# A change to a kernel

A Trainium2 kernel in Tile for eight cores. Each change is traced through the code before it is run; then its result is given, and at the end why.

## The inputs

From the reference program:

~~~python
kernel_name = 'mk_xattn_ffn_d1_seqx_r4_4c352e'
~~~

The reference program's inputs, by name, type and shape, before any split over the cores:

~~~text
x: bfloat16 [4, 512, 512]
ctx_1024: bfloat16 [4, 512, 256]
L0_xattn_Wq: bfloat16 [128, 256]
L0_xattn_bq: bfloat16 [128]
L0_xattn_Wk: bfloat16 [128, 256]
L0_xattn_bk: bfloat16 [128]
L0_ffn_W_up: bfloat16 [512, 512]
L0_ffn_W_down: bfloat16 [512, 512]
L0_ffn_W_gate: bfloat16 [8, 512]
L0_ffn_W_expert: bfloat16 [512, 512]
~~~

## The kernel

This version passes the check below.

~~~python
import concourse.bass as bass
import concourse.tile as tile
from concourse import mybir
from concourse.libnrt import (
    PhysicalAddress,
    get_dma_mask_from_physical,
    logical_to_physical_core_id,
)
BF = mybir.dt.bfloat16
F32 = mybir.dt.float32
ACTF = mybir.ActivationFunctionType
ALU = mybir.AluOpType
AX = mybir.AxisListType
ENG = mybir.EngineType
EPS = 1e-5
def input_shard_spec():
    return {
        "x": (("core_a", "core_b"), "hbm", None),
        "ctx_1024": (("core_a", "core_b"), None, None),
    }
def kernel(tc, ins, outs):
    nc = tc.nc
    ins = {k: v[tuple(slice(None) for _ in v.shape)] for k, v in ins.items()}
    x, ctx = ins["x"], ins["ctx_1024"]
    wq, wk = ins["L0_xattn_Wq"], ins["L0_xattn_Wk"]
    bq, bk = ins["L0_xattn_bq"], ins["L0_xattn_bk"]
    w_up, w_down = ins["L0_ffn_W_up"], ins["L0_ffn_W_down"]
    w_gate, w_exp = ins["L0_ffn_W_gate"], ins["L0_ffn_W_expert"]
    out = outs[0][:, :, :]
    with (
        tc.sbuf_pool(name="work", bufs=1) as wp,
        tc.psum_pool(name="ps_tp", bufs=1) as ptp,
        tc.psum_pool(name="ps_mm", bufs=3) as pmm,
    ):
        PIECES = [(0, 0, 256), (0, 256, 256), (1, 0, 256), (1, 256, 256)]
        recv = [wp.tile([128, 8, n], BF, name=f"recv{i}") for i, (_, _, n) in enumerate(PIECES)]
        osb = wp.tile([128, 2, 512], BF, name="osb")
        ctx_s = wp.tile([128, 4, 256], BF, name="ctx_s")
        ctx_v = ctx[0].rearrange("(t p) c -> p t c", p=128)
        wqk_s = wp.tile([128, 2, 256], BF, name="wqk_s")
        bqk_r = wp.tile([1, 2, 128], BF, name="bqk_r")
        x_s = wp.tile([128, 2, 512], BF, name="x_s")
        wup_s = wp.tile([128, 4, 512], BF, name="wup_s")
        wdn_s = wp.tile([128, 4, 512], BF, name="wdn_s")
        wex_s = wp.tile([128, 4, 512], BF, name="wex_s")
        wg_s = wp.tile([8, 512], BF, name="wg_s")
        ident = wp.tile([128, 128], BF, name="ident")
        warm = wp.tile([128, 512], BF, name="warm")
        nones = wp.tile([128, 128], BF, name="nones")
        one = wp.tile([1, 1], BF, name="one")
        epst = wp.tile([128, 1], F32, name="epst")
        with tc.collective(
            replica_groups=[list(range(8))], shared_outs=[r[:] for r in recv], sems=2 * len(PIECES)
        ) as cc:
          with tc.manual_schedule(engines={ENG.PE, ENG.DVE, ENG.Activation, ENG.Pool}):
            nc.sync.dma_start(out=ctx_s[:, 0:2, :], in_=ctx_v[:, 0:2, :])
            nc.sync.dma_start(out=ctx_s[:, 2:4, :], in_=ctx_v[:, 2:4, :])
            nc.sync.dma_start(out=wqk_s[:, 0, :], in_=wq)
            nc.sync.dma_start(out=wqk_s[:, 1, :], in_=wk)
            nc.sync.dma_start(out=x_s[:], in_=x[0].rearrange("(t p) d -> p t d", p=128))
            nc.sync.dma_start(out=bqk_r[:, 0, :], in_=bq.rearrange("(o p) -> o p", o=1))
            nc.sync.dma_start(out=bqk_r[:, 1, :], in_=bk.rearrange("(o p) -> o p", o=1))
            nc.sync.dma_start(out=wup_s[:], in_=w_up.rearrange("(t p) d -> p t d", p=128))
            nc.sync.dma_start(out=wdn_s[:], in_=w_down.rearrange("(t p) d -> p t d", p=128))
            nc.sync.dma_start(out=wex_s[:], in_=w_exp.rearrange("(t p) d -> p t d", p=128))
            nc.sync.dma_start(out=wg_s[:], in_=w_gate)
            nc.scalar.preload_act_table_set("natural_log_exp_and_others")
            nc.vector.memset(warm[:], 0.0)
            nc.vector.memset(nones[:], -1.0 / 512.0)
            nc.vector.memset(one[:], 1.0)
            nc.vector.memset(epst[:], EPS)
            nc.gpsimd.memset(ident[:], 0.0)
            nc.gpsimd.affine_select(
                out=ident[:], in_=ident[:], compare_op=ALU.not_equal,
                fill=1.0, base=0, pattern=[[-1, 128]], channel_multiplier=1,
            )
            idn = ident[:]
            def fill(n):
                wps = pmm.tile([128, 512], F32, name="wps", tag="mm")
                for i in range(n):
                    nc.tensor.matmul(wps[:], lhsT=warm[:, 0:128], rhs=warm[:], start=True, stop=True)
            fill(4)
            ctxT = wp.tile([128, 2, 512], BF, name="ctxT")
            ctxT_p = [ptp.tile([128, 512], BF, name="ctxT_p", tag="ab"[i]) for i in range(2)]
            wqkT_p = ptp.tile([128, 2, 2, 128], BF, name="wqkT_p", tag="c")
            wqkT = wp.tile([128, 2, 2, 128], BF, name="wqkT")
            for t in range(4):
                for cb in range(2):
                    nc.tensor.transpose(ctxT_p[cb][:, t * 128:(t + 1) * 128],
                                        ctx_s[:, t, cb * 128:(cb + 1) * 128], idn)
            for w in range(2):
                for cb in range(2):
                    nc.tensor.transpose(wqkT_p[:, w, cb, :], wqk_s[:, w, cb * 128:(cb + 1) * 128], idn)
            nc.vector.tensor_copy(ctxT[:, 0, :], ctxT_p[0][:])
            nc.scalar.copy(ctxT[:, 1, :], ctxT_p[1][:])
            nc.vector.tensor_copy(wqkT[:], wqkT_p[:])
            fill(1)
            b_p = ptp.tile([128, 2], F32, name="b_p", tag="sm")
            bqk = wp.tile([128, 2], F32, name="bqk")
            st6 = wp.tile([128, 2, 6], F32, name="st6")
            mv = wp.tile([128, 2, 2], F32, name="mv")
            ln1 = wp.tile([128, 2], F32, name="ln1")
            r1 = wp.tile([128, 2], F32, name="r1")
            xn = wp.tile([128, 2, 512], BF, name="xn")
            QT = wp.tile([128, 512], BF, name="QT")
            KT = wp.tile([128, 512], BF, name="KT")
            def proj(w, h, pool, tag):
                p = pool.tile([128, 256], F32, name="qk_p", tag=tag)
                for cb in range(2):
                    nc.tensor.matmul(p[:], lhsT=wqkT[:, w, cb, :], rhs=ctxT[:, cb, h * 256:(h + 1) * 256],
                                     start=cb == 0, stop=cb == 1)
                return p
            for w in range(2):
                nc.tensor.matmul(b_p[:, w:w + 1], lhsT=bqk_r[:, w, :], rhs=one[:],
                                 start=w == 0, stop=w == 1, skip_group_check=True)
            k0 = proj(1, 0, ptp, "d")
            k1 = proj(1, 1, pmm, "mm")
            q0 = proj(0, 0, pmm, "mm")
            q1 = proj(0, 1, pmm, "mm")
            nc.vector.bn_stats(st6[:, 0, :], x_s[:, 0, :])
            nc.vector.tensor_copy(bqk[:], b_p[:])
            nc.vector.tensor_scalar(KT[:, 0:256], k0[:], bqk[:, 1:2], None, op0=ALU.add)
            nc.scalar.activation(KT[:, 256:512], k1[:], ACTF.Identity, bias=bqk[:, 1:2])
            nc.vector.tensor_scalar(QT[:, 0:256], q0[:], bqk[:, 0:1], None, op0=ALU.add)
            nc.scalar.activation(QT[:, 256:512], q1[:], ACTF.Identity, bias=bqk[:, 0:1])
            nc.vector.bn_stats(st6[:, 1, :], x_s[:, 1, :])
            for t in range(2):
                nc.vector.bn_aggr(mv[:, t, :], st6[:, t, :])
            PT = wp.tile([128, 4, 4, 128], BF, name="PT")
            e_ps, pes, rss = {}, {}, {}
            def qk(q):
                e_ps[q] = pmm.tile([128, 512], F32, name="e_p", tag="mm")
                nc.tensor.matmul(e_ps[q][:], lhsT=QT[:, q * 128:(q + 1) * 128], rhs=KT[:], start=True, stop=True)
            def rowmax_exp(q):
                nmax = wp.tile([128, 1], F32, name="nmax", bufs=4)
                nc.vector.reduce_max(nmax[:], e_ps[q][:], axis=AX.X, negate=True)
                pes[q] = wp.tile([128, 512], BF, name="pe", bufs=4)
                rss[q] = wp.tile([128, 1], F32, name="ssum", bufs=4)
                nc.scalar.activation(pes[q][:], e_ps[q][:], ACTF.Exp, bias=nmax[:], accum_out=rss[q][:])
            def p_tr(q, p):
                for nb in range(4):
                    nc.tensor.transpose(p[:, nb, :], pes[q][:, nb * 128:(nb + 1) * 128], idn)
            xnT = wp.tile([128, 4, 256], BF, name="xnT")
            xsT = wp.tile([128, 4, 256], BF, name="xsT")
            def xT(src, name):
                p = ptp.tile([128, 4, 256], BF, name=name, tag="a")
                for kb in range(4):
                    for t in range(2):
                        nc.tensor.transpose(p[:, kb, t * 128:(t + 1) * 128], src[:, t, kb * 128:(kb + 1) * 128], idn)
                return p
            wupT = wp.tile([128, 4, 512], BF, name="wupT")
            wdnT = wp.tile([128, 4, 512], BF, name="wdnT")
            def wT(ws, h, tag):
                p = ptp.tile([128, 2, 512], BF, name="wT_p", tag=tag)
                for j in range(2):
                    for ot in range(4):
                        nc.tensor.transpose(p[:, j, ot * 128:(ot + 1) * 128],
                                            ws[:, ot, (h * 2 + j) * 128:(h * 2 + j + 1) * 128], idn)
                return p
            x1T = wp.tile([128, 4, 256], BF, name="x1T")
            x1c = wp.tile([128, 4, 256], BF, name="x1c")
            mub = wp.tile([128, 256], BF, name="mub")
            xps = {}
            def attn(q):
                xps[q] = pmm.tile([128, 256], F32, name="x1_ps", tag="mm")
                for nb in range(4):
                    nc.tensor.matmul(xps[q][:], lhsT=PT[:, q, nb, :], rhs=xnT[:, nb, :], start=nb == 0, stop=nb == 3)
            def resid(q):
                rs = wp.tile([128, 1], F32, name="rs", bufs=4)
                nc.vector.reciprocal(rs[:], rss[q][:])
                nc.vector.scalar_tensor_tensor(x1T[:, q, :], xps[q][:], rs[:], xsT[:, q, :],
                                               op0=ALU.mult, op1=ALU.add)
            def negmean(q):
                nc.tensor.matmul(mu_p[:], lhsT=nones[:], rhs=x1T[:, q, :], start=q == 0, stop=q == 3)
            xsT_p = xT(x_s, "xsT_p")
            nc.scalar.copy(xsT[:], xsT_p[:])
            qk(0)
            qk(1)
            nc.scalar.activation(ln1[:], mv[:, :, 1], ACTF.Ln, bias=epst[:])
            nc.scalar.activation(r1[:], ln1[:], ACTF.Exp, scale=-0.5)
            rowmax_exp(0)
            qk(2)
            wup0 = wT(wup_s, 0, "b")
            rowmax_exp(1)
            for t in range(2):
                nc.vector.tensor_scalar(xn[:, t, :], x_s[:, t, :], mv[:, t, 0:1], r1[:, t:t + 1],
                                        op0=ALU.subtract, op1=ALU.mult)
            pt0 = ptp.tile([128, 4, 128], BF, name="pt0", tag="c")
            p_tr(0, pt0)
            qk(3)
            xnT_p = xT(xn, "xnT_p")
            pt1 = ptp.tile([128, 4, 128], BF, name="pt1", tag="sm")
            p_tr(1, pt1)
            nc.scalar.copy(PT[:, 0, :, :], pt0[:])
            rowmax_exp(2)
            wup1 = wT(wup_s, 1, "d")
            rowmax_exp(3)
            nc.vector.tensor_copy(xnT[:], xnT_p[:])
            nc.vector.tensor_copy(PT[:, 1, :, :], pt1[:])
            pt2 = ptp.tile([128, 4, 128], BF, name="pt2", tag="c")
            p_tr(2, pt2)
            nc.scalar.copy(PT[:, 2, :, :], pt2[:])
            attn(0)
            pt3 = ptp.tile([128, 4, 128], BF, name="pt3", tag="sm")
            p_tr(3, pt3)
            nc.scalar.copy(PT[:, 3, :, :], pt3[:])
            resid(0)
            attn(1)
            nc.scalar.copy(wupT[:, 0:2, :], wup0[:])
            resid(1)
            attn(2)
            resid(2)
            attn(3)
            nc.scalar.copy(wupT[:, 2:4, :], wup1[:])
            wgT_p = ptp.tile([128, 4, 8], BF, name="wgT_p", tag="c")
            for kb in range(4):
                nc.tensor.transpose(wgT_p[:, kb, :], wg_s[:, kb * 128:(kb + 1) * 128], ident[0:8, 0:8])
            wgT = wp.tile([128, 4, 8], BF, name="wgT")
            nc.vector.tensor_copy(wgT[:], wgT_p[:])
            mu_p = ptp.tile([128, 256], F32, name="mu_p", tag="sm")
            x1_p = ptp.tile([128, 2, 512], BF, name="x1_p", tag="a")
            def x1_tr(q):
                for t in range(2):
                    nc.tensor.transpose(x1_p[:, t, q * 128:(q + 1) * 128], x1T[:, q, t * 128:(t + 1) * 128], idn)
            for q in range(2):
                negmean(q)
                x1_tr(q)
            wdn0 = wT(wdn_s, 0, "b")
            nc.scalar.copy(wdnT[:, 0:2, :], wdn0[:])
            negmean(2)
            x1_tr(2)
            resid(3)
            negmean(3)
            x1_tr(3)
            nc.vector.tensor_tensor(x1c[:, :, 0:128], x1T[:, :, 0:128],
                                    mu_p[:, 0:128].unsqueeze(1).to_broadcast([128, 4, 128]), op=ALU.add)
            wdn1 = wT(wdn_s, 1, "d")
            nc.scalar.copy(mub[:, 128:256], mu_p[:, 128:256])
            g = wp.tile([128, 2, 4, 128], BF, name="g")
            x1s = wp.tile([128, 2, 512], BF, name="x1s")
            t1 = wp.tile([128, 2, 512], F32, name="t1")
            s6 = wp.tile([128, 2, 6], F32, name="s6")
            m2 = wp.tile([128, 2, 2], F32, name="m2")
            l2 = wp.tile([128, 2], F32, name="l2")
            r2 = wp.tile([128, 2], F32, name="r2")
            top = wp.tile([128, 2, 8], F32, name="top")
            df = wp.tile([128, 2, 2], F32, name="df")
            pr = wp.tile([128, 2, 2], F32, name="pr")
            prs = wp.tile([128, 2], F32, name="prs")
            pri = wp.tile([128, 2], F32, name="pri")
            rw = wp.tile([128, 2, 2], F32, name="rw")
            rws = wp.tile([128, 2], F32, name="rws")
            sc = wp.tile([128, 2], F32, name="sc")
            def ln2(t):
                nc.vector.bn_stats(s6[:, t, :], x1_p[:, t, :])
                nc.vector.bn_aggr(m2[:, t, :], s6[:, t, :])
                nc.scalar.activation(l2[:, t:t + 1], m2[:, t, 1:2], ACTF.Ln, bias=epst[:])
                nc.scalar.activation(r2[:, t:t + 1], l2[:, t:t + 1], ACTF.Exp, scale=-0.5)
            def gate_logits(t):
                lg_p = ptp.tile([128, 8], F32, name="lg_p", tag="c")
                for kb in range(4):
                    nc.tensor.matmul(lg_p[:], lhsT=x1c[:, kb, t * 128:(t + 1) * 128], rhs=wgT[:, kb, :],
                                     start=kb == 0, stop=kb == 3)
                nc.vector.max(top[:, t, :], lg_p[:])
                nc.vector.tensor_scalar(df[:, t, :], top[:, t, 0:2], top[:, t, 0:1], None, op0=ALU.subtract)
                nc.scalar.activation(pr[:, t, :], df[:, t, :], ACTF.Exp, scale=r2[:, t:t + 1],
                                     accum_out=prs[:, t:t + 1])
            def gate_weights(t):
                nc.vector.reciprocal(pri[:, t:t + 1], prs[:, t:t + 1])
                nc.vector.tensor_scalar(rw[:, t, :], pr[:, t, :], pri[:, t:t + 1], 0.0, op0=ALU.mult, op1=ALU.add,
                                        accum_out=rws[:, t:t + 1])
                nc.vector.tensor_tensor(sc[:, t:t + 1], rws[:, t:t + 1], r2[:, t:t + 1], op=ALU.mult)
            def up(t):
                lt = slice(t * 128, (t + 1) * 128)
                z_p = pmm.tile([128, 4, 128], F32, name="z_p", tag="mm")
                for ob in range(4):
                    for kb in range(4):
                        nc.tensor.matmul(z_p[:, ob, :], lhsT=wupT[:, kb, ob * 128:(ob + 1) * 128],
                                         rhs=x1c[:, kb, lt], start=kb == 0, stop=kb == 3)
                nc.scalar.activation(g[:, t, :, :], z_p[:], ACTF.Relu)
            ex_ps, dn_ps = {}, {}
            def expert(i):
                t, c0, n = PIECES[i]
                ex_ps[i] = pmm.tile([128, n], F32, name="ex_p", tag="mm")
                for kb in range(4):
                    nc.tensor.matmul(ex_ps[i][:], lhsT=x1c[:, kb, t * 128:(t + 1) * 128], rhs=wex_s[:, kb, c0:c0 + n],
                                     start=kb == 0, stop=kb == 3)
            def down(i):
                t, c0, n = PIECES[i]
                dn_ps[i] = ptp.tile([128, n], F32, name="dn_p", tag=("sm", "d")[i % 2])
                for kb in range(4):
                    nc.tensor.matmul(dn_ps[i][:], lhsT=g[:, t, kb, :], rhs=wdnT[:, kb, c0:c0 + n],
                                     start=kb == 0, stop=kb == 3)
            def add_expert(i):
                t, c0, n = PIECES[i]
                nc.vector.scalar_tensor_tensor(t1[:, t, c0:c0 + n], ex_ps[i][:], sc[:, t:t + 1], x1s[:, t, c0:c0 + n],
                                               op0=ALU.mult, op1=ALU.add)
            def add_shared(i):
                t, c0, n = PIECES[i]
                nc.vector.scalar_tensor_tensor(osb[:, t, c0:c0 + n], dn_ps[i][:], r2[:, t:t + 1], t1[:, t, c0:c0 + n],
                                               op0=ALU.mult, op1=ALU.add)
            ln2(0)
            gate_logits(0)
            nc.scalar.copy(x1s[:, 0, :], x1_p[:, 0, :])
            nc.vector.tensor_tensor(x1c[:, :, 128:256], x1T[:, :, 128:256],
                                    mub[:, 128:256].unsqueeze(1).to_broadcast([128, 4, 128]), op=ALU.add)
            nc.vector.tensor_copy(wdnT[:, 2:4, :], wdn1[:])
            up(0)
            gate_weights(0)
            expert(0)
            ln2(1)
            down(0)
            add_expert(0)
            expert(1)
            add_shared(0)
            gate_logits(1)
            down(1)
            add_expert(1)
            gate_weights(1)
            add_shared(1)
            nc.scalar.copy(x1s[:, 1, :], x1_p[:, 1, :])
            up(1)
            expert(2)
            down(2)
            add_expert(2)
            add_shared(2)
            expert(3)
            add_expert(3)
            down(3)
            add_shared(3)
          out_v = out.rearrange("b s d -> (b s) d").rearrange("(r t p) d -> p r t d", r=8, t=2)
          def mask_of(rank, arm):
              chip0 = arm.logical - arm.logical % 8
              src = logical_to_physical_core_id(chip0 + rank, arm.node_id_4)
              dst = logical_to_physical_core_id(chip0, arm.node_id_4)
              return get_dma_mask_from_physical(src, dst), PhysicalAddress.from_phys(dst, node_id=arm.node_id_4)
          def lanes(rank, arm):
              return bin(mask_of(rank, arm)[0]).count("1")
          for arm in tc.SwitchCoreId([ENG.Pool, ENG.SP, ENG.Activation], n=256):
              rank = arm.logical % 8
              if rank == 0:
                  cc.wait_entry_barrier(synchronizes=[r[:] for r in recv])
                  groups = [[r for r in range(1, 8) if (lanes(r, arm) == 16) == near] for near in (True, False)]
                  for i, (t, c0, n) in enumerate(PIECES):
                      nc.sync.dma_start(out=out_v[:, 0, t, c0:c0 + n], in_=osb[:, t, c0:c0 + n])
                      for k, group in enumerate(groups):
                          if not group:
                              continue
                          queue = (nc.sync, nc.scalar)[k]
                          cc.wait_inc(cc.sems[2 * i + k], sum(lanes(r, arm) for r in group),
                                      acquire=[recv[i][:, r, :] for r in group])
                          runs = []
                          for r in group:
                              if runs and runs[-1][1] == r:
                                  runs[-1][1] = r + 1
                              else:
                                  runs.append([r, r + 1])
                          for a, b in runs:
                              queue.dma_start(out=out_v[:, a:b, t, c0:c0 + n], in_=recv[i][:, a:b, :])
              else:
                  mask, pa = mask_of(rank, arm)
                  k = 0 if lanes(rank, arm) == 16 else 1
                  for i, (t, c0, n) in enumerate(PIECES):
                      cc.remote_dma(recv[i][:, rank, :], osb[:, t, c0:c0 + n], remote_sem=cc.sems[2 * i + k],
                                    pid=pa.pnc, routing_id=pa.rid, dma_engine_mask=mask)
~~~

## The check

Each version is built for the chip and then run in the instruction-level simulator with its race detector on. The run must end, and the outputs must be finite and agree with the reference within bounds. A version can fail by a data race, a semaphore race, a deadlock, NaN or inf, wrong values, a read of memory that it has not written, or a refusal by the build. The simulator fills memory that was never written with NaN and refuses most reads of bytes that still belong to an earlier tile. Tile gives a tile its slot at its first write; tiles of one tag take their slots in the order in which the code first writes them, while other ready work may be reordered; a deadlock over slots is found when the kernel is built. The race detector takes semaphore waits and drains, with what follows from them, as order. Queue order serves between TensorE's matmuls and transposes, except in the row-tile case below; on another engine it does not order a compute instruction's write after an earlier compute instruction's read, whatever the distance. It also counts as data races, when nothing orders them, two engines on one PSUM bank and 32-partition quadrant, reads included; two matmuls from different row tiles of one tiling mode into one bank and quadrant; and two Pool instructions in which different Q7 cores both read or both write the same 16 partitions, the cores being counted from each operand's start partition. A wait on an engine's compute instruction covers its earlier compute instructions. Most reads of SBUF or PSUM bytes last written under another tensor's name are refused, padding included.

## Change 1, to the kernel above

~~~diff
--- before.py
+++ after.py
@@ -60,10 +60,10 @@
             nc.sync.dma_start(out=x_s[:], in_=x[0].rearrange("(t p) d -> p t d", p=128))
             nc.sync.dma_start(out=bqk_r[:, 0, :], in_=bq.rearrange("(o p) -> o p", o=1))
             nc.sync.dma_start(out=bqk_r[:, 1, :], in_=bk.rearrange("(o p) -> o p", o=1))
+            nc.sync.dma_start(out=wg_s[:], in_=w_gate)
             nc.sync.dma_start(out=wup_s[:], in_=w_up.rearrange("(t p) d -> p t d", p=128))
             nc.sync.dma_start(out=wdn_s[:], in_=w_down.rearrange("(t p) d -> p t d", p=128))
             nc.sync.dma_start(out=wex_s[:], in_=w_exp.rearrange("(t p) d -> p t d", p=128))
-            nc.sync.dma_start(out=wg_s[:], in_=w_gate)
             nc.scalar.preload_act_table_set("natural_log_exp_and_others")
             nc.vector.memset(warm[:], 0.0)
             nc.vector.memset(nones[:], -1.0 / 512.0)
@@ -82,20 +82,22 @@
             fill(4)
             ctxT = wp.tile([128, 2, 512], BF, name="ctxT")
             ctxT_p = [ptp.tile([128, 512], BF, name="ctxT_p", tag="ab"[i]) for i in range(2)]
-            wqkT_p = ptp.tile([128, 2, 2, 128], BF, name="wqkT_p", tag="c")
+            wkT_p = ptp.tile([128, 2, 128], BF, name="wkT_p", tag="c")
+            wqT_p = ptp.tile([128, 2, 128], BF, name="wqT_p", tag="sm")
             wqkT = wp.tile([128, 2, 2, 128], BF, name="wqkT")
             for t in range(4):
                 for cb in range(2):
                     nc.tensor.transpose(ctxT_p[cb][:, t * 128:(t + 1) * 128],
                                         ctx_s[:, t, cb * 128:(cb + 1) * 128], idn)
-            for w in range(2):
+            for w, p in ((1, wkT_p), (0, wqT_p)):
                 for cb in range(2):
-                    nc.tensor.transpose(wqkT_p[:, w, cb, :], wqk_s[:, w, cb * 128:(cb + 1) * 128], idn)
+                    nc.tensor.transpose(p[:, cb, :], wqk_s[:, w, cb * 128:(cb + 1) * 128], idn)
             nc.vector.tensor_copy(ctxT[:, 0, :], ctxT_p[0][:])
             nc.scalar.copy(ctxT[:, 1, :], ctxT_p[1][:])
-            nc.vector.tensor_copy(wqkT[:], wqkT_p[:])
+            nc.vector.tensor_copy(wqkT[:, 1], wkT_p[:])
+            nc.scalar.copy(wqkT[:, 0], wqT_p[:])
             fill(1)
-            b_p = ptp.tile([128, 2], F32, name="b_p", tag="sm")
+            b_p = ptp.tile([128, 2], F32, name="b_p", tag="d")
             bqk = wp.tile([128, 2], F32, name="bqk")
             st6 = wp.tile([128, 2, 6], F32, name="st6")
             mv = wp.tile([128, 2, 2], F32, name="mv")
@@ -110,20 +112,20 @@
                     nc.tensor.matmul(p[:], lhsT=wqkT[:, w, cb, :], rhs=ctxT[:, cb, h * 256:(h + 1) * 256],
                                      start=cb == 0, stop=cb == 1)
                 return p
+            k0 = proj(1, 0, pmm, "mm")
             for w in range(2):
                 nc.tensor.matmul(b_p[:, w:w + 1], lhsT=bqk_r[:, w, :], rhs=one[:],
                                  start=w == 0, stop=w == 1, skip_group_check=True)
-            k0 = proj(1, 0, ptp, "d")
+            q0 = proj(0, 0, pmm, "mm")
             k1 = proj(1, 1, pmm, "mm")
-            q0 = proj(0, 0, pmm, "mm")
-            q1 = proj(0, 1, pmm, "mm")
+            q1 = proj(0, 1, ptp, "c")
             nc.vector.bn_stats(st6[:, 0, :], x_s[:, 0, :])
             nc.vector.tensor_copy(bqk[:], b_p[:])
-            nc.vector.tensor_scalar(KT[:, 0:256], k0[:], bqk[:, 1:2], None, op0=ALU.add)
+            nc.scalar.activation(KT[:, 0:256], k0[:], ACTF.Identity, bias=bqk[:, 1:2])
             nc.scalar.activation(KT[:, 256:512], k1[:], ACTF.Identity, bias=bqk[:, 1:2])
+            nc.vector.bn_stats(st6[:, 1, :], x_s[:, 1, :])
             nc.vector.tensor_scalar(QT[:, 0:256], q0[:], bqk[:, 0:1], None, op0=ALU.add)
             nc.scalar.activation(QT[:, 256:512], q1[:], ACTF.Identity, bias=bqk[:, 0:1])
-            nc.vector.bn_stats(st6[:, 1, :], x_s[:, 1, :])
             for t in range(2):
                 nc.vector.bn_aggr(mv[:, t, :], st6[:, t, :])
             PT = wp.tile([128, 4, 4, 128], BF, name="PT")
@@ -140,7 +142,7 @@
             def p_tr(q, p):
                 for nb in range(4):
                     nc.tensor.transpose(p[:, nb, :], pes[q][:, nb * 128:(nb + 1) * 128], idn)
-            xnT = wp.tile([128, 4, 256], BF, name="xnT")
+            xnT = wp.tile([128, 2, 4, 128], BF, name="xnT")
             xsT = wp.tile([128, 4, 256], BF, name="xsT")
             def xT(src, name):
                 p = ptp.tile([128, 4, 256], BF, name=name, tag="a")
@@ -161,81 +163,97 @@
             x1c = wp.tile([128, 4, 256], BF, name="x1c")
             mub = wp.tile([128, 256], BF, name="mub")
             xps = {}
-            def attn(q):
-                xps[q] = pmm.tile([128, 256], F32, name="x1_ps", tag="mm")
+            xb_p = []
+            def attn(q, t):
+                if t == 0:
+                    xps[q] = pmm.tile([128, 128], F32, name="x1_ps", tag="mm")
+                    o = xps[q][:]
+                else:
+                    if q == 0:
+                        xb_p.append(ptp.tile([128, 4, 128], F32, name="xb_p", tag="c"))
+                    o = xb_p[0][:, q, :]
                 for nb in range(4):
-                    nc.tensor.matmul(xps[q][:], lhsT=PT[:, q, nb, :], rhs=xnT[:, nb, :], start=nb == 0, stop=nb == 3)
-            def resid(q):
-                rs = wp.tile([128, 1], F32, name="rs", bufs=4)
-                nc.vector.reciprocal(rs[:], rss[q][:])
-                nc.vector.scalar_tensor_tensor(x1T[:, q, :], xps[q][:], rs[:], xsT[:, q, :],
+                    nc.tensor.matmul(o, lhsT=PT[:, q, nb, :], rhs=xnT[:, t, nb, :], start=nb == 0, stop=nb == 3)
+            rs = wp.tile([128, 4], F32, name="rs")
+            def resid(q, t):
+                src = xps[q][:] if t == 0 else xb_p[0][:, q, :]
+                lt = slice(t * 128, (t + 1) * 128)
+                if t == 0:
+                    nc.vector.reciprocal(rs[:, q:q + 1], rss[q][:])
+                nc.vector.scalar_tensor_tensor(x1T[:, q, lt], src, rs[:, q:q + 1], xsT[:, q, lt],
                                                op0=ALU.mult, op1=ALU.add)
-            def negmean(q):
-                nc.tensor.matmul(mu_p[:], lhsT=nones[:], rhs=x1T[:, q, :], start=q == 0, stop=q == 3)
+            def negmean(t, q):
+                lt = slice(t * 128, (t + 1) * 128)
+                nc.tensor.matmul(mu_p[:, lt], lhsT=nones[:], rhs=x1T[:, q, lt], start=q == 0, stop=q == 3)
             xsT_p = xT(x_s, "xsT_p")
-            nc.scalar.copy(xsT[:], xsT_p[:])
             qk(0)
             qk(1)
             nc.scalar.activation(ln1[:], mv[:, :, 1], ACTF.Ln, bias=epst[:])
             nc.scalar.activation(r1[:], ln1[:], ACTF.Exp, scale=-0.5)
+            nc.scalar.copy(xsT[:], xsT_p[:])
+            nc.gpsimd.tensor_scalar(xn[:, 1, :], x_s[:, 1, :], mv[:, 1, 0:1], r1[:, 1:2],
+                                    op0=ALU.subtract, op1=ALU.mult)
             rowmax_exp(0)
             qk(2)
+            wgT_p = ptp.tile([128, 4, 8], BF, name="wgT_p", tag="sm")
+            for kb in range(4):
+                nc.tensor.transpose(wgT_p[:, kb, :], wg_s[:, kb * 128:(kb + 1) * 128], ident[0:8, 0:8])
+            wgT = wp.tile([128, 4, 8], BF, name="wgT")
             wup0 = wT(wup_s, 0, "b")
             rowmax_exp(1)
-            for t in range(2):
-                nc.vector.tensor_scalar(xn[:, t, :], x_s[:, t, :], mv[:, t, 0:1], r1[:, t:t + 1],
-                                        op0=ALU.subtract, op1=ALU.mult)
+            nc.vector.tensor_scalar(xn[:, 0, :], x_s[:, 0, :], mv[:, 0, 0:1], r1[:, 0:1],
+                                    op0=ALU.subtract, op1=ALU.mult)
+            nc.vector.tensor_copy(wgT[:], wgT_p[:])
+            rowmax_exp(2)
+            qk(3)
             pt0 = ptp.tile([128, 4, 128], BF, name="pt0", tag="c")
             p_tr(0, pt0)
-            qk(3)
-            xnT_p = xT(xn, "xnT_p")
+            rowmax_exp(3)
+            xnT_p = ptp.tile([128, 2, 4, 128], BF, name="xnT_p", tag="a")
+            def xn_tr(t):
+                for nb in range(4):
+                    nc.tensor.transpose(xnT_p[:, t, nb, :], xn[:, t, nb * 128:(nb + 1) * 128], idn)
+            xn_tr(0)
             pt1 = ptp.tile([128, 4, 128], BF, name="pt1", tag="sm")
             p_tr(1, pt1)
-            nc.scalar.copy(PT[:, 0, :, :], pt0[:])
-            rowmax_exp(2)
+            xn_tr(1)
+            nc.vector.tensor_copy(PT[:, 0, :, :], pt0[:])
+            nc.vector.tensor_copy(PT[:, 1, :, :], pt1[:])
             wup1 = wT(wup_s, 1, "d")
-            rowmax_exp(3)
-            nc.vector.tensor_copy(xnT[:], xnT_p[:])
-            nc.vector.tensor_copy(PT[:, 1, :, :], pt1[:])
             pt2 = ptp.tile([128, 4, 128], BF, name="pt2", tag="c")
             p_tr(2, pt2)
             nc.scalar.copy(PT[:, 2, :, :], pt2[:])
-            attn(0)
+            for t in range(2):
+                nc.vector.tensor_copy(xnT[:, t], xnT_p[:, t])
             pt3 = ptp.tile([128, 4, 128], BF, name="pt3", tag="sm")
             p_tr(3, pt3)
             nc.scalar.copy(PT[:, 3, :, :], pt3[:])
-            resid(0)
-            attn(1)
+            attn(0, 0)
+            resid(0, 0)
+            attn(1, 0)
+            resid(1, 0)
             nc.scalar.copy(wupT[:, 0:2, :], wup0[:])
-            resid(1)
-            attn(2)
-            resid(2)
-            attn(3)
+            attn(2, 0)
+            resid(2, 0)
+            attn(3, 0)
+            resid(3, 0)
             nc.scalar.copy(wupT[:, 2:4, :], wup1[:])
-            wgT_p = ptp.tile([128, 4, 8], BF, name="wgT_p", tag="c")
-            for kb in range(4):
-                nc.tensor.transpose(wgT_p[:, kb, :], wg_s[:, kb * 128:(kb + 1) * 128], ident[0:8, 0:8])
-            wgT = wp.tile([128, 4, 8], BF, name="wgT")
-            nc.vector.tensor_copy(wgT[:], wgT_p[:])
-            mu_p = ptp.tile([128, 256], F32, name="mu_p", tag="sm")
+            attn(0, 1)
+            attn(1, 1)
+            mu_p = ptp.tile([128, 272], F32, name="mu_p", tag="sm")
             x1_p = ptp.tile([128, 2, 512], BF, name="x1_p", tag="a")
-            def x1_tr(q):
-                for t in range(2):
-                    nc.tensor.transpose(x1_p[:, t, q * 128:(q + 1) * 128], x1T[:, q, t * 128:(t + 1) * 128], idn)
-            for q in range(2):
-                negmean(q)
-                x1_tr(q)
+            def x1_tr(t, q):
+                nc.tensor.transpose(x1_p[:, t, q * 128:(q + 1) * 128], x1T[:, q, t * 128:(t + 1) * 128], idn)
+            for q in range(4):
+                negmean(0, q)
+            for q in range(4):
+                x1_tr(0, q)
+            nc.vector.tensor_tensor(x1c[:, :, 0:128], x1T[:, :, 0:128],
+                                    mu_p[:, 0:128].unsqueeze(1).to_broadcast([128, 4, 128]), op=ALU.add)
+            attn(2, 1)
+            attn(3, 1)
             wdn0 = wT(wdn_s, 0, "b")
             nc.scalar.copy(wdnT[:, 0:2, :], wdn0[:])
-            negmean(2)
-            x1_tr(2)
-            resid(3)
-            negmean(3)
-            x1_tr(3)
-            nc.vector.tensor_tensor(x1c[:, :, 0:128], x1T[:, :, 0:128],
-                                    mu_p[:, 0:128].unsqueeze(1).to_broadcast([128, 4, 128]), op=ALU.add)
-            wdn1 = wT(wdn_s, 1, "d")
-            nc.scalar.copy(mub[:, 128:256], mu_p[:, 128:256])
             g = wp.tile([128, 2, 4, 128], BF, name="g")
             x1s = wp.tile([128, 2, 512], BF, name="x1s")
             t1 = wp.tile([128, 2, 512], F32, name="t1")
@@ -257,12 +275,13 @@
                 nc.scalar.activation(l2[:, t:t + 1], m2[:, t, 1:2], ACTF.Ln, bias=epst[:])
                 nc.scalar.activation(r2[:, t:t + 1], l2[:, t:t + 1], ACTF.Exp, scale=-0.5)
             def gate_logits(t):
-                lg_p = ptp.tile([128, 8], F32, name="lg_p", tag="c")
-                for kb in range(4):
-                    nc.tensor.matmul(lg_p[:], lhsT=x1c[:, kb, t * 128:(t + 1) * 128], rhs=wgT[:, kb, :],
+                lg_p = mu_p[:, 256 + 8 * t:264 + 8 * t]
+                for kb in range(4):
+                    nc.tensor.matmul(lg_p, lhsT=x1c[:, kb, t * 128:(t + 1) * 128], rhs=wgT[:, kb, :],
                                      start=kb == 0, stop=kb == 3)
-                nc.vector.max(top[:, t, :], lg_p[:])
+                nc.vector.max(top[:, t, :], lg_p)
                 nc.vector.tensor_scalar(df[:, t, :], top[:, t, 0:2], top[:, t, 0:1], None, op0=ALU.subtract)
+            def gate_exp(t):
                 nc.scalar.activation(pr[:, t, :], df[:, t, :], ACTF.Exp, scale=r2[:, t:t + 1],
                                      accum_out=prs[:, t:t + 1])
             def gate_weights(t):
@@ -273,10 +292,11 @@
             def up(t):
                 lt = slice(t * 128, (t + 1) * 128)
                 z_p = pmm.tile([128, 4, 128], F32, name="z_p", tag="mm")
-                for ob in range(4):
-                    for kb in range(4):
+                for kb in range(4):
+                    for ob in range(4):
                         nc.tensor.matmul(z_p[:, ob, :], lhsT=wupT[:, kb, ob * 128:(ob + 1) * 128],
-                                         rhs=x1c[:, kb, lt], start=kb == 0, stop=kb == 3)
+                                         rhs=x1c[:, kb, lt], start=kb == 0 and ob == 0, stop=kb == 3,
+                                         skip_group_check=True)
                 nc.scalar.activation(g[:, t, :, :], z_p[:], ACTF.Relu)
             ex_ps, dn_ps = {}, {}
             def expert(i):
@@ -287,7 +307,7 @@
                                      start=kb == 0, stop=kb == 3)
             def down(i):
                 t, c0, n = PIECES[i]
-                dn_ps[i] = ptp.tile([128, n], F32, name="dn_p", tag=("sm", "d")[i % 2])
+                dn_ps[i] = ptp.tile([128, n], F32, name="dn_p", tag=("b", "d")[i % 2])
                 for kb in range(4):
                     nc.tensor.matmul(dn_ps[i][:], lhsT=g[:, t, kb, :], rhs=wdnT[:, kb, c0:c0 + n],
                                      start=kb == 0, stop=kb == 3)
@@ -300,26 +320,38 @@
                 nc.vector.scalar_tensor_tensor(osb[:, t, c0:c0 + n], dn_ps[i][:], r2[:, t:t + 1], t1[:, t, c0:c0 + n],
                                                op0=ALU.mult, op1=ALU.add)
             ln2(0)
+            for q in range(2):
+                resid(q, 1)
+            up(0)
+            wdn1 = wT(wdn_s, 1, "d")
             gate_logits(0)
+            gate_exp(0)
             nc.scalar.copy(x1s[:, 0, :], x1_p[:, 0, :])
+            nc.vector.tensor_copy(wdnT[:, 2:4, :], wdn1[:])
+            gate_weights(0)
+            expert(0)
+            for q in range(2, 4):
+                resid(q, 1)
+            down(0)
+            add_expert(0)
+            add_shared(0)
+            for q in range(4):
+                negmean(1, q)
+            nc.scalar.copy(mub[:, 128:256], mu_p[:, 128:256])
+            expert(1)
+            for q in range(4):
+                x1_tr(1, q)
             nc.vector.tensor_tensor(x1c[:, :, 128:256], x1T[:, :, 128:256],
                                     mub[:, 128:256].unsqueeze(1).to_broadcast([128, 4, 128]), op=ALU.add)
-            nc.vector.tensor_copy(wdnT[:, 2:4, :], wdn1[:])
-            up(0)
-            gate_weights(0)
-            expert(0)
-            ln2(1)
-            down(0)
-            add_expert(0)
-            expert(1)
-            add_shared(0)
-            gate_logits(1)
             down(1)
             add_expert(1)
-            gate_weights(1)
             add_shared(1)
+            ln2(1)
             nc.scalar.copy(x1s[:, 1, :], x1_p[:, 1, :])
             up(1)
+            gate_logits(1)
+            gate_exp(1)
+            gate_weights(1)
             expert(2)
             down(2)
             add_expert(2)
@@ -342,7 +374,8 @@
                   cc.wait_entry_barrier(synchronizes=[r[:] for r in recv])
                   groups = [[r for r in range(1, 8) if (lanes(r, arm) == 16) == near] for near in (True, False)]
                   for i, (t, c0, n) in enumerate(PIECES):
-                      nc.sync.dma_start(out=out_v[:, 0, t, c0:c0 + n], in_=osb[:, t, c0:c0 + n])
+                      if c0 + n == 512:
+                          nc.sync.dma_start(out=out_v[:, 0, t, :], in_=osb[:, t, :])
                       for k, group in enumerate(groups):
                           if not group:
                               continue
~~~

### Trace

1. The hunks, in order.
 - The `wg_s` load moves ahead of three other SP loads.
 - `wqkT_p` is split into `wkT_p` (tag "c") and `wqT_p` (tag "sm"). `b_p` moves to "d", and the copies are split over DVE and ACT.
 - `k0`, `q0` and `k1` go to "mm" and `q1` to "c". KT's first half moves to ACT, and the second `bn_stats` moves up.
 - `xnT` becomes `[128, 2, 4, 128]`.
 - `attn`, `resid` and `negmean` are split by `t`. New are `xb_p` ("c") and one `rs` of `[128, 4]`.
 - `xn[:, 1, :]` moves to Pool. `wgT_p` moves to "sm" and is made early. The `PT` and `xnT` copies are reordered.
 - `mu_p` grows to `[128, 272]` and also holds the gate logits. `gate_exp` is split off.
 - `up` runs kb outermost, with a single start. `dn_p` uses "b" and "d". The tail is reordered.
 - Rank 0 stores `osb` once per `t`.

2. Slots in `ptp`, one bank per tag. Question: does any tile's first write come before the last read of the tile it replaces?
 - "a": `ctxT_p[0]` (DVE copy), `xsT_p` (ACT copy, before `xn_tr(0)`), `xnT_p` (two DVE copies, before `x1_tr(0, 0)`), `x1_p`.
 - "b": `ctxT_p[1]`, `wup0` (ACT copy to `wupT[:, 0:2]`, before `wdn0`), `wdn0` (copied at once), `dn` 0 (read by `add_shared(0)`), `dn` 2.
 - "c": `wkT_p` (DVE copy), `q1` (ACT Identity), `pt0` (DVE copy, printed before `p_tr(2, pt2)`), `pt2` (ACT copy), `xb_p`.
 - "d": `b_p`, `wup1` (ACT copy), `wdn1` (DVE copy, before `down(1)`), `dn` 1, `dn` 3.
 - "sm": `wqT_p`, `wgT_p` (DVE copy, before `p_tr(1, pt1)`), `pt1`, `pt3` (ACT copy), `mu_p`.
 In every pair the last read is written earlier than the replacing write, so no engine waits on work queued behind it.

3. Slots in `pmm`, three banks. The order is two `wps`, `k0`, `q0`, `k1`, `e0` to `e3`, four `x1_ps`, `z0`, `ex0`, `ex1`, `z1`, `ex2`, `ex3`. At `qk(3)`, `e0`, `e1` and `e2` are the three before it, and `rowmax_exp(0)` is printed earlier. At `attn(3, 0)`, `xps[0]` was read by `resid(0, 0)`. In the tail, `ex1` comes after `z0`'s Relu and `add_expert(0)`; `z1` comes after `add_expert(1)`. No cycle appears. The eight banks are still 5 + 3.

4. Q and K routing. The loop `for w, p in ((1, wkT_p), (0, wqT_p))` transposes `wqk_s[:, 1]`, which holds `wk`, into `wkT_p`, and that goes to `wqkT[:, 1]`. `proj(1, ·)` reads index 1, so K stays K. The biases `bqk[:, 1:2]` for KT and `bqk[:, 0:1]` for QT match. The column start in `b_p` is as it was, alone in bank "d".

5. The Pool instruction. `nc.gpsimd.tensor_scalar(xn[:, 1, :], x_s[:, 1, :], mv[:, 1, 0:1], r1[:, 1:2], ...)` has only SBUF operands, so the rule that GpSimd cannot touch PSUM is met. All start at partition 0, as `affine_select` on `ident` does, so each Q7 core keeps its own 16 partitions. `r1` is written by the ACT Exp printed just before it, and `mv` by `bn_aggr`. DVE writes only `xn[:, 0, :]`, a disjoint range. `xn_tr(1)` comes after both, so the bytes exist when PE reads them.

6. Layout of `xnT`. `xnT_p[:, t, nb, :]` is the transpose of block `nb` of `xn[:, t]`; `attn` uses `xnT[:, t, nb, :]` against `PT[:, q, nb, :]`, the same contraction as before. Trip q=0, t=0 writes `[128, 128]`; trip q=3, t=1 writes `xb_p[:, 3, :]`. `rs[:, q:q+1]` is written by `resid(q, 0)`, and all four of these precede any `resid(q, 1)`.

7. Groups in `xb_p`. Each `attn(q, 1)` has a start at nb=0, which clears the bits of the whole bank. Question: does that hurt a neighbour's sum? The Trainium skill's PSUM page says the clear touches bits, not data, and that only an open group is harmed. The four matmuls of `attn(0, 1)` are all issued before `attn(1, 1)`, and PE matmuls complete in program order. Every group is closed when the next begins.

8. Reads of `xb_p`. `resid(0, 1)` reads column block 0 while `attn(2, 1)` and `attn(3, 1)` write the same bank. They are printed earlier, and Tile's tracking serializes any same-bank pair of two engines within a tensor, disjoint columns included. `resid(0, 1)` therefore waits for `attn(3, 1)`.

9. `mu_p`: 272 × 4 = 1088 bytes, inside one 2 KiB bank. The order on PE is `negmean(0, 0..3)` into 0:128, `gate_logits(0)` into 256:264, `negmean(1, 0..3)` into 128:256, `gate_logits(1)` into 264:272. Each group runs start to stop before the next.
 The reads: x1c's first half reads 0:128, and `gate_logits(0)` needs that x1c, so it follows. `nc.vector.max` reads 256:264 before `negmean(1, 0)`; besides the bank edge, `down(0)` on PE needs `wdnT[:, 2:4]`, a DVE write behind that max. ACT's `mub` copy precedes x1c's second half, which `gate_logits(1)` needs. All bank meetings are ordered.

10. `up`, start only at kb=0, ob=0. The start clears all 512 columns' bits. At ob=1..3, kb=0 the bits are clear, so the matmul overwrites; at kb=1..3 they are set, so it adds. Four terms per column is the right sum. Nothing else enters that bank between. `skip_group_check=True` stands, the form already used on `b_p`.

11. `x1_p`. `x1_tr(0, 0..3)` fills `[:, 0, :]`, which `ln2(0)` and the ACT copy to `x1s[:, 0, :]` read. `x1_tr(1, q)` writes the other half of the same bank later, behind those reads by the bank edge. `ln2(1)` follows it. The half it reads is fully written.

12. Tail inputs. `up(0)` needs both `wupT` copies and x1c's first half, all earlier. `gate_exp(0)` uses `r2[:, 0:1]` from `ln2(0)`; `gate_exp(1)` follows `ln2(1)`. `add_expert(0)` finds `sc[:, 0:1]` and `x1s[:, 0, :]` written; `add_expert(2)` finds `sc[:, 1:2]` after `gate_weights(1)`. `down(0)` finds both `wdnT` halves.

13. Output. `c0 + n == 512` holds for i=1 and i=3, so `out_v[:, 0, 0, :]` and `out_v[:, 0, 1, :]` are each stored once, 512 columns. Semaphore counts and waits are untouched. SP may now wait for remote piece 0 before storing `osb`, but no sender depends on that store.

14. Weighing. No step leaves a fault. The riskiest new accesses are the shared `mu_p` bank and the early `resid(0, 1)` read of `xb_p`, closed by closed groups in PE order and same-bank serialization. The Pool `tensor_scalar` is the remaining build risk, but its operands are legal. The version is expected to pass.

Verdict before the run: it passes the check (chance of passing: 88 in 100).

### Result

The version passed the check.

## Why change 1 passed

A near version deadlocked:

~~~text
concourse.bass_interp.DeadlockException: Deadlock detected!
Tile lg_p_434 (needed by I-435, InstMatmult from kernel.py::280) is waiting for a slot of tag 'sm' of pool 'ps_tp' (bufs=1); all of that tag's slots are held by mu_p_357.
If the tiles on a line above must be live at the same time, raise bufs= for their tag or give some of them another tag.
Core 0, ins I-436, InstMatmult from kernel.py::280 deadlocked waiting for instruction I-435, InstMatmult from kernel.py::280 to start in instruction I-436
Core 0, ins I-437, InstMatmult from kernel.py::280 deadlocked waiting for instruction I-436, InstMatmult from kernel.py::280 to start in instruction I-437
[cut]
~~~

From that version to this one:

~~~diff
--- before.py
+++ after.py
@@ -241,5 +241,5 @@
             attn(0, 1)
             attn(1, 1)
-            mu_p = ptp.tile([128, 256], F32, name="mu_p", tag="sm")
+            mu_p = ptp.tile([128, 272], F32, name="mu_p", tag="sm")
             x1_p = ptp.tile([128, 2, 512], BF, name="x1_p", tag="a")
             def x1_tr(t, q):
@@ -276,9 +276,9 @@
                 nc.scalar.activation(r2[:, t:t + 1], l2[:, t:t + 1], ACTF.Exp, scale=-0.5)
             def gate_logits(t):
-                lg_p = ptp.tile([128, 8], F32, name="lg_p", tag=("sm", "c")[t])
-                for kb in range(4):
-                    nc.tensor.matmul(lg_p[:], lhsT=x1c[:, kb, t * 128:(t + 1) * 128], rhs=wgT[:, kb, :],
+                lg_p = mu_p[:, 256 + 8 * t:264 + 8 * t]
+                for kb in range(4):
+                    nc.tensor.matmul(lg_p, lhsT=x1c[:, kb, t * 128:(t + 1) * 128], rhs=wgT[:, kb, :],
                                      start=kb == 0, stop=kb == 3)
-                nc.vector.max(top[:, t, :], lg_p[:])
+                nc.vector.max(top[:, t, :], lg_p)
                 nc.vector.tensor_scalar(df[:, t, :], top[:, t, 0:2], top[:, t, 0:1], None, op0=ALU.subtract)
             def gate_exp(t):
~~~

The tightest place is tag "sm" of `ps_tp`, which has one slot. `mu_p` is first written by `negmean(0, 0)` and stays live long after: `negmean(1, q)` still writes it, and `nc.scalar.copy(mub[:, 128:256], mu_p[:, 128:256])` reads it. `gate_logits(0)` is printed between those uses.

In the near version `lg_p` was a separate tile with `tag=("sm", "c")[t]`, so at t=0 it needed the slot that `mu_p` held. The message says so: `lg_p_434` waits for tag 'sm', held by `mu_p_357`. `mu_p` could be released only after `negmean(1, q)`, which PE issues behind the waiting matmuls, with PE listed in `manual_schedule`. The release thus stood behind the waiter. The slot conflict comes from the message; the later uses and PE position come from the code.

Here `lg_p = mu_p[:, 256 + 8 * t:264 + 8 * t]` asks for no slot. 272 fp32 columns are 1088 bytes, within one 2 KiB bank. Sharing the bank is sound by the PSUM page's rule: a start clears bits, not data, and harms only an open group. The groups run one after another on PE, and `nc.vector.max(top[:, t, :], lg_p)` lies under Tile's same-bank ordering. `xb_p` holds by the same rule. In `z_p` four column groups are open at once, so only the first matmul has a start; the other three find their bits clear and overwrite.

The trace in hindsight. Step 2 decided it: its "sm" list ends with `mu_p`, so nothing waits for that slot. Step 9 closed the shared bank.

Two small statements are false, neither bearing on the outcome. Step 1, "`k0`, `q0` and `k1` go to "mm"": `q0` and `k1` were already in "mm"; only `k0` came from "d". Step 5, "printed just before it", of the Exp that writes `r1`: `nc.scalar.copy(xsT[:], xsT_p[:])` stands between; the dependency is unchanged.

The run settles step 14's doubt about the Pool `tensor_scalar` for the build and simulator, and shows no slot cycle in either pool. On a chip it is not run.

To carry over. When engine order is manual and a tag has one slot, check whether any tile of that tag is first written between the holder's first and last uses; if the data moves into the holder's bank instead, check that its accumulation groups do not overlap, or that they use disjoint columns and only the first matmul in the bank has a start, as in `z_p`.
